# A change to a kernel

A Trainium2 kernel in raw Bass. Each change is traced through the code before it is run; then its result is given, and at the end why.

## The inputs

The reference program's inputs, by name, type and shape:

~~~text
L0_attn_x: float32 [8, 1024, 128]
L0_attn_Qw: float32 [128, 128]
L0_attn_Kw: float32 [128, 128]
L0_attn_Vw: float32 [128, 128]
L0_ffn_Wg: float32 [16, 128]
L0_ffn_bias_corr: float32 [16]
L0_ffn_W1: float32 [16, 64, 128]
L0_ffn_W2: float32 [16, 128, 64]
L0_ffn_Ws1: float32 [128, 128]
L0_ffn_Ws2: float32 [128, 128]
~~~

## The kernel

This version passes the check below. Parts that the changes do not touch are left out, as marked.

~~~python
from contextlib import ExitStack
import concourse.bass as bass
from concourse import mybir
F32 = mybir.dt.float32
F32R = mybir.dt.float32r
BF16 = mybir.dt.bfloat16
I32 = mybir.dt.int32
ALU = mybir.AluOpType
ACT = mybir.ActivationFunctionType
AX = mybir.AxisListType
P = 128
LN_EPS = 1e-5
# ... lines 13 to 21 left out
class FfnSems:
    def __init__(self, sem, tag):
# ... lines 24 to 26 left out
        self.shift_done = sem(tag + "shift_done")
        self.xn_done = sem(tag + "xn_done")
        self.xnT_done = sem(tag + "xnT_done")
        self.xf_done = sem(tag + "xf_done")
        self.xhi_done = sem(tag + "xhi_done")
        self.xlo_done = sem(tag + "xlo_done")
        self.lg_done = sem(tag + "lg_done")
        self.sig_done = sem(tag + "sig_done")
        self.route = sem(tag + "route")
# ... lines 36 to 44 stand in the diff
        self.oT_copied = sem(tag + "oT_copied")
        self.oTr_done = sem(tag + "oTr_done")
        self.res_done = sem(tag + "res_done")
class AttentionSems:
    def __init__(self, sem):
        self.stat = sem("a_stat")
        self.var_done = sem("a_var_done")
# ... lines 52 to 69 left out
def macaron_kernel(nc, x, Qw, Kw, Vw, Wg, bias_corr, W1, W2, Ws1, Ws2, out):
    B, S, D = x.shape
    E, I, _ = W1.shape
    NT = B * S // P
    TG = 4
    GT = TG * P
    NG = NT // TG
# ... lines 77 to 96 stand in the diff
        def sem(name):
            return ctx.enter_context(nc.semaphore(name))
        x_sb = sb("x_sb", [P, NT + PADT, D])
        w_raw = sb("w_raw", [P, 2 * NCH * P])
        w1_raw = w_raw[:, 0:NCH * P].rearrange("p (c n) -> p c n", n=P)
        w2_raw = w_raw[:, NCH * P:].rearrange("p (c n) -> p c n", n=P)
        qk_raw = sb("qk_raw", [P, 2, D])
        wg_raw = sb("wg_raw", [E, D])
        w1_hi = sb("w1_hi", [P, NCH, P], F32R)
        w1_lo = sb("w1_lo", [P, NCH, P], F32R)
        w2_hi = sb("w2_hi", [P, NCH, D], F32R)
        w2_lo = sb("w2_lo", [P, NCH, D], F32R)
        wgT = sb("wgT", [P, E])
        qkT = sb("qkT", [P, 2, P])
        m_hi = sb("m_hi", [P, P], F32R)
        m_f = sb("m_f", [P, P])
        m_lo = sb("m_lo", [P, P], F32R)
        vw = sb("vw", [P, D])
        bias_bc = sb("bias_bc", [P, E])
        ident = sb("ident", [P, P])
        identb = sb("identb", [P, P], BF16)
        maskb = sb("maskb", [P, P], BF16)
        earlier = sb("earlier", [P, TG, N_GRP, N_GRP])
        tick = sb("tick", [P, 1])
        neg_half = sb("neg_half", [P, QT])
        bn = sb("bn", [P, QT, 6])
        mv = sb("mv", [P, QT, 2])
# ... lines 124 to 130 stand in the diff
        inv = sb("inv", [P, TG, E])
        inv_u = sb("inv_u", [P, TG, E])
        inv_w = sb("inv_w", [P, TG, E])
        root = sb("root", [P, TG, E])
        choice = sb("choice", [P, TG, E])
        pair_hi = sb("pair_hi", [P, TG * N_GRP, 2])
        pair_lo = sb("pair_lo", [P, TG * N_GRP, 2])
# ... lines 138 to 144 left out
        masked = sb("masked", [P, TG, E])
        cand = sb("cand", [P, TG, E + 4])
        top8 = sb("top8", [P, TG, 8])
        wanted = sb("wanted", [P, TG, 8])
        marked = sb("marked", [P, TG, E + 4])
        chosen = sb("chosen", [P, TG, E])
# ... lines 151 to 158 stand in the diff
        g_hi = shared_r[:, 0:RING * GT].rearrange("p (r n) -> p r n", r=RING)
        g_lo = shared_r[:, RING * GT:].rearrange("p (r n) -> p r n", r=RING)
        oT = sb("oT", [P, GT])
        zn = sb("zn", [P, UN, QT, D])
        z_hi = sb("z_hi", [P, UN, S], F32R)
        z_lo = sb("z_lo", [P, UN, S], F32R)
        q_hi = shared_r[:, 0:UN * S].rearrange("p (u n) -> p u n", u=UN)
        q_lo = shared_r[:, UN * S:2 * UN * S].rearrange("p (u n) -> p u n", u=UN)
        nmax = sb("nmax", [P, UN, QT])
        rsum = sb("rsum", [P, UN, QT])
        rinv = sb("rinv", [P, 2, QT // 2])
# ... lines 170 to 183 stand in the diff
        u_ps = psum[:, 7, :]
        x_in = [sem(f"x_in{g}") for g in range(4)]
        x_rest = sem("x_rest")
        w1_in, w2_in, small_in = sem("w1_in"), sem("w2_in"), sem("small_in")
        const_done, self_done = sem("const_done"), sem("const_self")
        wt_done, wt_hi, wt_free = sem("wt_done"), sem("wt_hi"), sem("wt_free")
        m_done, m_copied, m_hi_done, m_ready = sem("m_done"), sem("m_copied"), sem("m_hi_done"), sem("m_ready")
        stored = sem("stored")
        FF = [FfnSems(sem, "f0_"), FfnSems(sem, "f1_")]
        AT = AttentionSems(sem)
        def wait(eng, s, value):
            if not (isinstance(value, int) and value <= 0):
                eng.wait_ge(s, value)
        block = ctx.enter_context(nc.Block())
        @block.sync
        def _(sp):
            for g in range(2):
                sp.dma_start(x_sb[:, TG * g:TG * (g + 1), :], x_v[:, TG * g:TG * (g + 1), :]).then_inc(x_in[g], 16)
            w1_rows = W1.rearrange("e i h -> (e i) h").rearrange("(c p) h -> p c h", p=P)
            sp.dma_start(w1_raw[:, 0:NC, :], w1_rows).then_inc(w1_in, 16)
            sp.dma_start(w1_raw[:, NC, :], Ws1).then_inc(w1_in, 16)
# ... lines 205 to 223 stand in the diff
            nc.gpsimd.affine_select(out=maskb[:], in_=maskb[:], compare_op=ALU.is_ge, fill=MASKED, base=0,
                                    pattern=[[-1, P]], channel_multiplier=1).then_inc(const_done, 1)
            nc.gpsimd.affine_select(out=earlier[:], in_=earlier[:], compare_op=ALU.is_gt, fill=0.0, base=0,
                                    pattern=[[0, TG], [1, N_GRP], [-1, N_GRP]], channel_multiplier=0).then_inc(const_done, 1)
            nc.gpsimd.memset(x_sb[:, NT:NT + PADT, :], 0.0).then_inc(const_done, 1)
            def inv_std(S_, n, tiles, readers=None):
                pool.wait_ge(S_.var_done, n + 1)
                if readers:
                    wait(pool, readers, n)
                nc.gpsimd.tensor_tensor(rstd[:, 0:tiles], mv[:, 0:tiles, 1], neg_half[:, 0:tiles],
                                        ALU.pow).then_inc(S_.rstd_done, 1)
            def ffn(F):
                def norm_root(g):
                    pool.wait_ge(F.wsum_done, g + 1)
                    wait(pool, F.scw_done, g)
                    nc.gpsimd.tensor_tensor(wroot[:], wsum[:], neg_half[:, 0:TG], ALU.pow).then_inc(F.norm_done, 1)
                def lo_part(m, j):
                    pool.wait_ge(F.sq_done, m + 1)
                    nc.gpsimd.tensor_tensor(g_lo[:, j % RING, :], g_f[:, j % RING, :], g_hi[:, j % RING, :].bitcast(F32),
                                            ALU.subtract).then_inc(F.glo_done, 1)
                def body(i, last):
                    for u in range(UN):
                        g = i * UN + u
                        for c in range(NCH):
                            j = u * NCH + c
# ... lines 249 to 262 stand in the diff
                with pool.Fori(1, NG // UN - 1) as i:
                    body(i, False)
                body(NG // UN - 1, True)
            ffn(FF[0])
            with pool.Fori(0, B + 1) as n:
                inv_std(AT, n, QT)
            ffn(FF[1])
        @block.scalar
        def _(sc):
            copy = lambda o, i, scale=1.0: nc.scalar.activation(o, i, ACT.Copy, scale=scale)
            sc.dma_start(w2_raw[:, 0:NC, :].rearrange("h c (j i) -> h (c j) i", i=I),
                         W2.rearrange("e h i -> h e i")).then_inc(w2_in, 16)
            sc.dma_start(w2_raw[:, NC, :], Ws2).then_inc(w2_in, 16)
            sc.dma_start(wg_raw[:], Wg).then_inc(small_in, 16)
            sc.dma_start(bias_bc[:], bias_corr.rearrange("(a e) -> a e", a=1).broadcast_to([P, E])).then_inc(small_in, 16)
            sc.dma_start(qk_raw[:, 0, :], Qw).then_inc(small_in, 16)
            sc.dma_start(qk_raw[:, 1, :], Kw).then_inc(small_in, 16)
            sc.dma_start(vw[:], Vw).then_inc(small_in, 16)
            def normalise(F, g):
                sc.wait_ge(F.shift_done, g + 1)
                wait(sc, F.xnT_done, g)
                for t in range(TG):
                    ins = nc.scalar.activation(xn[:, t, :], x_sb[:, bass.ds(g * TG + t, 1), :].rearrange("p t d -> p (t d)"),
                                               ACT.Identity, bias=shift[:, t:t + 1], scale=rstd[:, t:t + 1])
                ins.then_inc(F.xn_done, 1)
            sc.wait_ge(const_done, 5)
            copy(identb[:], ident[:]).then_inc(m_copied, 1)
            normalise(FF[0], 0)
            for w in range(5):
                sc.wait_ge(wt_done, w + 1)
                src = up_ps[w % 2]
                if w < 2:
                    copy(w1_hi[:, 4 * w:4 * w + 4, :].rearrange("p c n -> p (c n)"), src).then_inc(wt_hi, 1)
                elif w < 4:
                    copy(w2_hi[:, 4 * (w - 2):4 * (w - 2) + 4, :].rearrange("p c n -> p (c n)"), src).then_inc(wt_hi, 1)
                else:
                    copy(w1_hi[:, NC, :], src[:, 0:P])
                    copy(w2_hi[:, NC, :], src[:, P:2 * P])
                    copy(qkT[:].rearrange("p c n -> p (c n)"), src[:, 2 * P:4 * P]).then_inc(wt_hi, 1)
# ... lines 302 to 334 stand in the diff
                        for c in range(NCH):
                            j = u * NCH + c
                            if c == 0 and not (first and u == 0):
                                oT_copy(g - 1, 1 - u)
# ... lines 339 to 358 stand in the diff
                with sc.Fori(1, NG // UN - 1) as i:
                    body(i, False, False)
                body(NG // UN - 1, False, True)
                oT_copy(NG - 1, (NG - 1) % UN)
            def attention():
                A = AT
                def z_hi_copy(b, u, half):
                    sc.wait_ge(A.t_done, 2 * b + half + 1)
                    copy(z_hi[:, u, half * 512:half * 512 + 512], misc_ps).then_inc(A.zhi_done, 1)
                def q_hi_copy(b, u, half):
                    sc.wait_ge(A.q_done, 2 * b + half + 1)
                    copy(q_hi[:, u, half * 512:half * 512 + 512], misc_ps).then_inc(A.qhi_done, 1)
                def uT_copy(b, half):
                    sc.wait_ge(A.u_done, 2 * b + half + 1)
                    wait(sc, A.out_done, 2 * (b - 1) + half + 1)
                    copy(uT[:, half, :], u_ps).then_inc(A.uT_done, 1)
                def exp(b, t, u):
                    m = QT * b + t
                    sc.wait_ge(A.max_done, m + 1)
                    wait(sc, A.tp_done, m + 1 - PR)
# ... lines 379 to 381 left out
                def pT_copy(b, t):
                    m = QT * b + t
                    half, q0 = t // HQ, (t % HQ) * P
                    sc.wait_ge(A.tp_done, m + 1)
                    if t % HQ == 0:
                        wait(sc, A.u_done, 2 * (b - 1) + half + 1)
# ... lines 388 to 425 left out
        def _(v):
            tt = nc.vector.tensor_tensor
# ... lines 428 to 432 left out
            v.wait_ge(FF[0].stat, n_const)
            def lo_parts(w):
                v.wait_ge(wt_hi, w + 1)
                src = up_ps[w % 2]
                if w < 2:
                    cs = slice(4 * w, 4 * w + 4)
                    flat = lambda a: a[:, cs, :].rearrange("p c n -> p (c n)")
                    tt(flat(w1_lo), src, f32(flat(w1_hi)), ALU.subtract).then_inc(wt_free, 1)
                elif w < 4:
                    cs = slice(4 * (w - 2), 4 * (w - 2) + 4)
                    flat = lambda a: a[:, cs, :].rearrange("p c n -> p (c n)")
                    tt(flat(w2_lo), src, f32(flat(w2_hi)), ALU.subtract).then_inc(wt_free, 1)
                elif w == 4:
                    tt(w1_lo[:, NC, :], src[:, 0:P], f32(w1_hi[:, NC, :]), ALU.subtract)
                    tt(w2_lo[:, NC, :], src[:, P:2 * P], f32(w2_hi[:, NC, :]), ALU.subtract).then_inc(wt_free, 1)
            def carry():
                nc.vector.memset(tick[:], 0.0)
            def norm_stats(S_, n, tile0, tiles):
                for t in range(tiles):
                    nc.vector.bn_stats(bn[:, t, :], x_sb[:, bass.ds(tile0 + t, 1), :].rearrange("p t d -> p (t d)")).then_inc(S_.stat, 1)
            def norm_mean(S_, n, tiles, base):
                v.wait_ge(S_.stat, base + n * (2 * tiles) + tiles)
                carry()
                for t in range(tiles):
                    nc.vector.bn_aggr(mv[:, t, :], bn[:, t, :]).then_inc(S_.stat, 1)
            def norm_eps(S_, n, tiles, base):
                v.wait_ge(S_.stat, base + (n + 1) * (2 * tiles))
                nc.vector.tensor_scalar(mv[:, 0:tiles, 1], mv[:, 0:tiles, 1], LN_EPS, None, ALU.add).then_inc(S_.var_done, 1)
            def norm_apply(S_, n, tile0, tiles, dst, done):
                v.wait_ge(S_.rstd_done, n + 1)
                for t in range(tiles):
                    ins = nc.vector.tensor_scalar(dst[:, t, :], x_sb[:, bass.ds(tile0 + t, 1), :].rearrange("p t d -> p (t d)"),
                                                  mv[:, t, 0:1], rstd[:, t:t + 1], ALU.subtract, ALU.mult)
                ins.then_inc(done, 1)
            F0 = FF[0]
            def ffn(F, phase):
                base = n_const if phase == 0 else 0
                STEPS = (2, 7, 4, 6, 4, 4, 5, 5, 1, 0)
                N_ROUTE = sum(STEPS)
                def norm_shift(g):
                    v.wait_ge(F.rstd_done, g + 1)
                    wait(v, F.xn_done, g)
                    nc.vector.scalar_tensor_tensor(shift[:], mv[:, 0:TG, 0], -1.0, rstd[:, 0:TG],
                                                   ALU.mult, ALU.mult).then_inc(F.shift_done, 1)
                def norm(g):
                    norm_stats(F, g, g * TG, TG)
                    wait(v, F.shift_done, g)
                    norm_mean(F, g, TG, base)
                    norm_eps(F, g, TG, base)
# ... lines 482 to 488 stand in the diff
                    def do(ins):
                        ins.then_inc(F.route, 1)
                        at[1] += 1
                    def settled():
                        v.wait_ge(F.route, at[0] + at[1])
                    newton = (lambda: do(nc.vector.scalar_tensor_tensor(inv_u[:], inv[:], -0.5, score, ALU.mult, ALU.mult)),
                              lambda: do(tt(inv_w[:], inv_u[:], inv[:], ALU.mult)),
                              lambda: do(nc.vector.scalar_tensor_tensor(inv[:], inv_w[:], 1.5, inv[:], ALU.add, ALU.mult)))
                    if part == 0:
                        v.wait_ge(F.sig_done, g + 1)
                        wait(v, F.scw_done, g)
# ... lines 500 to 559 left out
                    if part == 7:
# ... lines 561 to 563 left out
                        do(nc.vector.scalar_tensor_tensor(chosen[:], marked[:, :, 0:E], PICKED, score, ALU.is_ge, ALU.mult))
                        do(nc.vector.scalar_tensor_tensor(chosen_root[:], marked[:, :, 0:E], PICKED, root[:], ALU.is_ge, ALU.mult))
                    if part == 8:
                        settled()
                        do(nc.vector.tensor_reduce(wsum[:], chosen[:], AX.X, ALU.add))
                        settled()
                        nc.vector.tensor_scalar(wsum[:], wsum[:], ROUTE_EPS, 1.0 / ROUTE_SCALE,
# ... lines 571 to 592 stand in the diff
                    nc.vector.scalar_tensor_tensor(xs, tr_ps, 0.5, xs, ALU.mult, ALU.add).then_inc(F.res_done, 1)
# ... lines 594 to 620 stand in the diff
                else:
                    v.wait_ge(AT.fin_done, 2 * B)
                norm(0)
                if phase == 0:
                    v.wait_ge(x_in[1], 16)
                norm(1)
                if phase == 0:
                    for w in range(5):
# ... lines 629 to 644 stand in the diff
                body(0, True, False)
                with v.Fori(1, NG // UN - 1) as i:
                    body(i, False, False)
                body(NG // UN - 1, False, True)
                residual(NG - 1)
            def attention():
                A = AT
                def z_lo_part(b, u, half):
                    v.wait_ge(A.zhi_done, 2 * b + half + 1)
                    cs = slice(half * 512, half * 512 + 512)
                    tt(z_lo[:, u, cs], misc_ps, f32(z_hi[:, u, cs]), ALU.subtract).then_inc(A.zlo_done, 1)
                def q_lo_part(b, u, half):
                    v.wait_ge(A.qhi_done, 2 * b + half + 1)
                    cs = slice(half * 512, half * 512 + 512)
                    tt(q_lo[:, u, cs], misc_ps, f32(q_hi[:, u, cs]), ALU.subtract).then_inc(A.qlo_done, 1)
                def row_max(b, t, u):
                    v.wait_ge(A.sc_done, QT * b + t + 1)
                    nc.vector.tensor_reduce(nmax[:, u, t:t + 1], sc_ps[t % 2][:, 0:(t + 1) * P], AX.X, ALU.max,
                                            negate=True).then_inc(A.max_done, 1)
                def norm(b, u):
                    wait(v, A.u_done, 2 * (b - 1))
                    norm_stats(A, b, b * QT, QT)
                    norm_mean(A, b, QT, 0)
                    norm_eps(A, b, QT, 0)
                    norm_apply(A, b, b * QT, QT, zn[:, u], A.zn_done)
                def finish(b, u, half):
                    v.wait_ge(A.exp_done, QT * b + HQ * (half + 1))
                    nc.vector.reciprocal(rinv[:, half, :], rsum[:, u, half * HQ:(half + 1) * HQ]).then_inc(A.rinv_done, 1)
                    v.wait_ge(A.rinv_done, 2 * b + half + 1)
                    v.wait_ge(A.out_done, 2 * b + half + 1)
                    for t in range(HQ):
                        xs = x_sb[:, bass.ds(b * QT + half * HQ + t, 1), :].rearrange("p t d -> p (t d)")
                        ins = nc.vector.scalar_tensor_tensor(xs, misc_ps[:, t * P:(t + 1) * P], rinv[:, half, t:t + 1], xs,
                                                             ALU.mult, ALU.add)
                    ins.then_inc(A.fin_done, 1)
# ... lines 680 to 699 left out
                v.wait_ge(FF[0].res_done, NG)
# ... lines 701 to 713 left out
        def _(pe):
            mm = nc.tensor.matmul
            def split3(out_, l_hi, l_lo, r_hi, r_lo, start=True, stop=True):
                mm(out_, l_hi, r_hi, start=start, stop=False)
                mm(out_, l_hi, r_lo, start=False, stop=False)
                return mm(out_, l_lo, r_hi, start=False, stop=stop)
            pe.wait_ge(const_done, 5)
            pe.wait_ge(w1_in, 32)
            for w in range(6):
# ... lines 723 to 732 left out
                elif w < 4:
                    srcs = [w2_raw[:, 4 * (w - 2) + c, :] for c in range(4)]
                elif w == 4:
                    srcs = [w1_raw[:, NC, :], w2_raw[:, NC, :], qk_raw[:, 0, :], qk_raw[:, 1, :]]
                else:
                    srcs = []
                    nc.tensor.transpose(dst[:, 0:E], wg_raw[:], ident[0:E, 0:E]).then_inc(wt_done, 1)
                for c, src in enumerate(srcs):
                    ins = nc.tensor.transpose(dst[:, c * P:(c + 1) * P], src, ident[:])
# ... lines 742 to 748 stand in the diff
            def ffn(F):
# ... lines 750 to 780 stand in the diff
                        wait(pe, F.oT_copied, g - 1)
                    split3(o_ps[u], w2_hi[:, c, :], w2_lo[:, c, :], g_hi[:, j % RING, :], g_lo[:, j % RING, :],
                           start=(c == 0), stop=(c == NCH - 1)).then_inc(F.down_done, 1)
                def o_transpose(g, copied):
                    pe.wait_ge(F.oT_copied, g + 1)
                    pe.wait_ge(F.xf_done, copied)
                    wait(pe, F.res_done, g)
                    for t in range(TG):
                        ins = nc.tensor.transpose(tr_ps[:, t * P:(t + 1) * P], oT[:, t * P:(t + 1) * P], ident[:])
                    ins.then_inc(F.oTr_done, 1)
                def body(i, first, last):
                    for u in range(UN):
                        g = i * UN + u
                        for c in range(NCH):
# ... lines 795 to 825 stand in the diff
                    if half == 0:
                        pe.wait_ge(A.zn_done, b + 1)
                        wait(pe, A.fin_done, 2 * (b - 1))
                        wait(pe, A.qlo_done, 2 * b)
                    else:
                        pe.wait_ge(A.zlo_done, 2 * b + 1)
                    for t in range(HQ):
                        ins = nc.tensor.transpose(misc_ps[:, t * P:(t + 1) * P], zn[:, u, half * HQ + t, :], ident[:])
                    ins.then_inc(A.t_done, 1)
                def q_product(b, u, half):
# ... lines 836 to 840 left out
                    split3(misc_ps, m_hi[:], m_lo[:], z_hi[:, u, cs], z_lo[:, u, cs]).then_inc(A.q_done, 1)
                def score(b, t, u):
                    if t % HQ == 0:
                        pe.wait_ge(A.qlo_done, 2 * b + t // HQ + 1)
                    wait(pe, A.exp_done, QT * b + t - 1)
# ... lines 846 to 848 left out
                    for c0 in range(0, w, 512):
                        c1 = min(c0 + 512, w)
                        ins = split3(dst[:, c0:c1], q_hi[:, u, qs], q_lo[:, u, qs], z_hi[:, u, c0:c1], z_lo[:, u, c0:c1],
                                     stop=(c1 < w))
                    mm(dst[:, t * P:w], identb[:], maskb[:], start=False, stop=True).then_inc(A.sc_done, 1)
                def prob_transpose(b, t):
                    m = QT * b + t
                    pe.wait_ge(A.exp_done, m + 1)
                    wait(pe, A.pT_done, m)
                    for k in range(t + 1):
                        ins = nc.tensor.transpose(tp_ps[:, k * P:(k + 1) * P], prob[:, t % PR, k * P:(k + 1) * P], ident[:])
                    ins.then_inc(A.tp_done, 1)
                def mix(b, u, half, k0, k1):
                    last = (half + 1) * HQ
                    if k0 == 0:
                        pe.wait_ge(A.pT_done, QT * b + last)
                        wait(pe, A.uT_done, 2 * b + half)
                    for k in range(k0, k1):
                        q0 = max(0, k - half * HQ) * P
                        ins = mm(u_ps[:, q0:], zn[:, u, k, :], pT[half][:, k, q0:], start=(k == 0), stop=(k == last - 1))
                    if k1 == last:
                        ins.then_inc(A.u_done, 1)
                def values(b, half):
                    pe.wait_ge(A.uT_done, 2 * b + half + 1)
                    if half == 0:
                        wait(pe, A.qlo_done, min(2 * b + 4, 2 * B + 1) if isinstance(b, int) else 2 * b + 4)
                    else:
                        pe.wait_ge(A.fin_done, 2 * b + 1)
                    for t in range(HQ):
                        ins = mm(misc_ps[:, t * P:(t + 1) * P], uT[:, half, t * P:(t + 1) * P], vw[:], start=True, stop=True)
# ... lines 879 to 926 left out
def kernel(**inputs):
# ... lines 928 to 937 left out
    shape = inputs["L0_attn_x"].shape
# ... lines 939 to 942 left out
~~~

## The check

Each version is built for the chip and then run in the instruction-level simulator with its race detector on. The run must end, and the outputs must be finite and agree with the reference within bounds. A version can fail by a data race, a semaphore race, a deadlock, NaN or inf, wrong values, a read of memory that it has not written, or a refusal by the build. The simulator fills memory that was never written with NaN and refuses most reads of bytes that still belong to an earlier tile. The race detector takes semaphore waits and drains, with what follows from them, as order. Queue order serves between TensorE's matmuls and transposes, except in the row-tile case below; on another engine it does not order a compute instruction's write after an earlier compute instruction's read, whatever the distance. It also counts as data races, when nothing orders them, two engines on one PSUM bank and 32-partition quadrant, reads included; two matmuls from different row tiles of one tiling mode into one bank and quadrant; and two Pool instructions in which different Q7 cores both read or both write the same 16 partitions, the cores being counted from each operand's start partition. A wait on an engine's compute instruction covers its earlier compute instructions. Most reads of SBUF or PSUM bytes last written under another tensor's name are refused, padding included.

## Change 1, to the kernel above

~~~diff
--- before.py
+++ after.py
@@ -36,9 +36,12 @@
         self.wsum_done = sem(tag + "wsum_done")
         self.norm_done = sem(tag + "norm_done")
         self.scw_done = sem(tag + "scw_done")
+        self.scwT_done = sem(tag + "scwT_done")
+        self.wT_done = sem(tag + "wT_done")
+        self.w_stored = sem(tag + "w_stored")
+        self.w_loaded = sem(tag + "w_loaded")
         self.up_done = sem(tag + "up_done")
         self.s_done = sem(tag + "s_done")
-        self.sT_done = sem(tag + "sT_done")
         self.sq_done = sem(tag + "sq_done")
         self.glo_done = sem(tag + "glo_done")
         self.down_done = sem(tag + "down_done")
@@ -77,20 +80,19 @@
     F = E * I + Ws1.shape[0]
     NCH = F // P
     NC = E * I // P
-    TH = 3
-    FT = F // TH
-    NU = TG * TH
-    XE = F // I
     QT = S // P
     EG = E // N_GRP
     UN = 2
-    AHEAD = 3
+    AHEAD = 4
+    HB = 3
     RING = 6
+    PREP = 4
     PR = 4
     PADT = QT
-    assert D == P and Ws1.shape[0] == P and (NCH * UN) % RING == 0 and NG % UN == 0 and FT % P == 0
+    assert D == P and Ws1.shape[0] == P and NCH * UN % RING == 0 and NCH * UN % HB == 0 and NG % UN == 0 and PADT >= 2 * TG
     x_v = x.rearrange("b (t p) d -> p (b t) d", p=P)
     out_v = out.rearrange("b (t p) d -> p (b t) d", p=P)
+    scratch = nc.dram_tensor("scratch", [2, NG, E, GT], F32, kind="Internal").ap()
     with ExitStack() as ctx:
         def sb(name, shape, dt=F32):
             return ctx.enter_context(nc.sbuf_tensor(name, shape, dt))
@@ -124,7 +126,7 @@
         rstd = sb("rstd", [P, QT])
         shift = sb("shift", [P, TG])
         xn = sb("xn", [P, TG, D])
-        x_f = sb("x_f", [P, GT])
+        x_f = sb("x_f", [P, UN, GT])
         x_hi = sb("x_hi", [P, UN, GT], F32R)
         x_lo = sb("x_lo", [P, UN, GT], F32R)
         scores = sb("scores", [P, UN, TG, E])
@@ -151,8 +153,10 @@
         wsum = sb("wsum", [P, TG])
         chosen_root = sb("chosen_root", [P, TG, E])
         wroot = sb("wroot", [P, TG])
-        scw = sb("scw", [P, UN, TG, XE])
-        s_sb = sb("s_sb", [P, UN, TG, F])
+        scw = sb("scw", [P, TG, E])
+        wT = sb("wT", [E, GT])
+        wb = sb("wb", [P, UN, NC, GT])
+        s_sb = sb("s_sb", [P, HB, GT])
         shared = sb("shared", [P, PR * S])
         shared_r = sb("shared_r", [P, 2 * RING * GT], F32R)
         g_f = shared[:, 0:RING * GT].rearrange("p (r n) -> p r n", r=RING)
@@ -170,14 +174,14 @@
         prob = shared[:].rearrange("p (r n) -> p r n", r=PR)
         HQ = QT // 2
         pT = [w_raw[:, 0:HQ * HQ * P].rearrange("p (k q) -> p k q", k=HQ),
-              s_sb[:, 1].rearrange("p t f -> p (t f)")[:, 0:QT * HQ * P].rearrange("p (k q) -> p k q", k=QT)]
-        uT = sb("uT", [P, 2, HQ * P])
+              wb[:, 1].rearrange("p c n -> p (c n)")[:, 0:QT * HQ * P].rearrange("p (k q) -> p k q", k=QT)]
+        uT = s_sb[:, 0:2, :]
         psum = ctx.enter_context(nc.psum_tensor("psum", [P, 8, 512], F32))
-        up_ps = [psum[:, 0, :], psum[:, 1, :]]
-        sT_ps = [psum[:, 2, :], psum[:, 3, :]]
-        o_ps = [psum[:, 4, :], psum[:, 5, :]]
-        tr_ps = psum[:, 6, :]
-        lg_ps = psum[:, 7, :]
+        up_ps = [psum[:, b, :] for b in range(HB)]
+        o_ps = [psum[:, 3, :], psum[:, 4, :]]
+        tr_ps = psum[:, 5, :]
+        lg_ps = psum[:, 6, :]
+        wT_ps = psum[:, 7, :]
         sc_ps = [psum[:, 0:2, :].rearrange("p a n -> p (a n)"), psum[:, 2:4, :].rearrange("p a n -> p (a n)")]
         tp_ps = psum[:, 4:6, :].rearrange("p a n -> p (a n)")
         misc_ps = psum[:, 6, :]
@@ -205,19 +209,42 @@
             for g in range(2, 4):
                 sp.dma_start(x_sb[:, TG * g:TG * (g + 1), :], x_v[:, TG * g:TG * (g + 1), :]).then_inc(x_in[g], 16)
             sp.dma_start(x_sb[:, 4 * TG:NT, :], x_v[:, 4 * TG:NT, :]).then_inc(x_rest, 16)
-            def store(g):
-                sp.wait_ge(FF[1].res_done, g + 1)
-                sp.dma_start(out_v[:, bass.ds(g * TG, TG), :], x_sb[:, bass.ds(g * TG, TG), :]).then_inc(stored, 16)
-            with sp.Fori(0, NG) as g:
-                store(g)
+            def ffn(phase):
+                F = FF[phase]
+                def spread(n, u):
+                    sp.wait_ge(F.wT_done, n + 1)
+                    row = scratch[phase, bass.ds(n, 1)].rearrange("n e t -> (n e) t")
+                    sp.dma_start(row, wT[:]).then_inc(F.w_stored, 16)
+                    sp.wait_ge(F.w_stored, 16 * (n + 1))
+                    if not (isinstance(n, int) and n < 2):
+                        sp.wait_ge(F.s_done, NCH * (n - 1) + 1)
+                    for e in range(P // I):
+                        src = scratch[phase, bass.ds(n, 1)].rearrange("n (c e) t -> (n e) c t", e=P // I)[e:e + 1]
+                        sp.dma_start(wb[e * I:(e + 1) * I, u], src.broadcast_to([I, NC, GT])).then_inc(F.w_loaded, 16)
+                def store(g):
+                    sp.wait_ge(F.res_done, g + 1)
+                    sp.dma_start(out_v[:, bass.ds(g * TG, TG), :], x_sb[:, bass.ds(g * TG, TG), :]).then_inc(stored, 16)
+                for n in range(2 * UN):
+                    spread(n, n % UN)
+                    if phase == 1 and n == 2 * UN - 1:
+                        store(n - 3)
+                with sp.Fori(2, NG // UN) as i:
+                    for u in range(UN):
+                        spread(i * UN + u, u)
+                        if phase == 1:
+                            store(i * UN + u - 3)
+                if phase == 1:
+                    for g in range(NG - 3, NG):
+                        store(g)
+            ffn(0)
+            ffn(1)
             sp.wait_ge(stored, 16 * NG)
         @block.gpsimd
         def _(pool):
             nc.gpsimd.memset(ident[:], 0.0).then_inc(self_done, 1)
             nc.gpsimd.memset(maskb[:], 0.0).then_inc(self_done, 1)
             nc.gpsimd.memset(earlier[:], 1.0).then_inc(self_done, 1)
-            nc.gpsimd.memset(neg_half[:], -0.5)
-            nc.gpsimd.memset(scw[:], 1.0).then_inc(const_done, 1)
+            nc.gpsimd.memset(neg_half[:], -0.5).then_inc(const_done, 1)
             pool.wait_ge(self_done, 3)
             nc.gpsimd.affine_select(out=ident[:], in_=ident[:], compare_op=ALU.not_equal, fill=1.0, base=0,
                                     pattern=[[-1, P]], channel_multiplier=1).then_inc(const_done, 1)
@@ -249,14 +276,13 @@
                             if not (last and j + AHEAD >= UN * NCH):
                                 lo_part(i * (UN * NCH) + j + AHEAD, (j + AHEAD) % (UN * NCH))
                             if c == 2 and not last:
-                                inv_std(F, g + 3, TG, F.xn_done)
-                            if c == 7 and not last:
-                                norm_root(g + 2)
-                inv_std(F, 0, TG)
-                inv_std(F, 1, TG, F.xn_done)
-                norm_root(0)
-                inv_std(F, 2, TG, F.xn_done)
-                norm_root(1)
+                                inv_std(F, g + PREP, TG, F.xn_done)
+                            if c == 8 and not last:
+                                norm_root(g + 3)
+                for n in range(PREP):
+                    inv_std(F, n, TG, F.xn_done)
+                    if n < 3:
+                        norm_root(n)
                 for m in range(AHEAD):
                     lo_part(m, m)
                 body(0, False)
@@ -302,33 +328,37 @@
             sc.wait_ge(wt_done, 6)
             copy(wgT[:], up_ps[1][:, 0:E]).then_inc(wt_hi, 1)
             sc.wait_ge(m_done, 1)
-            copy(m_f[:], sT_ps[0][:, 0:P], scale=float(D) ** -0.5).then_inc(m_copied, 1)
+            copy(m_f[:], up_ps[2][:, 0:P], scale=float(D) ** -0.5).then_inc(m_copied, 1)
             sc.wait_ge(m_copied, 2)
             copy(m_hi[:], m_f[:]).then_inc(m_hi_done, 1)
             def ffn(F, phase):
-                def x_copy(g):
+                def x_copy(g, u):
                     sc.wait_ge(F.xnT_done, g + 1)
-                    wait(sc, F.xlo_done, g)
-                    wait(sc, F.lg_done, g)
-                    copy(x_f[:], tr_ps).then_inc(F.xf_done, 1)
+                    wait(sc, F.xlo_done, g - 1)
+                    wait(sc, F.lg_done, g - 1)
+                    copy(x_f[:, u, :], tr_ps).then_inc(F.xf_done, 1)
                 def x_hi_copy(g, u):
                     sc.wait_ge(F.xf_done, g + 1)
-                    wait(sc, F.up_done, NU * (g - 1))
-                    copy(x_hi[:, u, :], x_f[:]).then_inc(F.xhi_done, 1)
+                    wait(sc, F.up_done, NCH * (g - 1))
+                    copy(x_hi[:, u, :], x_f[:, u, :]).then_inc(F.xhi_done, 1)
                 def sigmoid(g, u):
                     sc.wait_ge(F.lg_done, g + 1)
                     wait(sc, F.scw_done, g - 1)
                     nc.scalar.activation(scores[:, u].rearrange("p t e -> p (t e)"), lg_ps[:, 0:TG * E],
                                          ACT.Sigmoid).then_inc(F.sig_done, 1)
+                def wT_copy(g):
+                    sc.wait_ge(F.scwT_done, g + 1)
+                    wait(sc, F.w_stored, 16 * g)
+                    copy(wT[:], wT_ps[0:E, :]).then_inc(F.wT_done, 1)
                 def oT_copy(g, u):
                     sc.wait_ge(F.down_done, NCH * (g + 1))
                     wait(sc, F.oTr_done, g)
                     copy(oT[:], o_ps[u]).then_inc(F.oT_copied, 1)
                 def square(m, j):
-                    sc.wait_ge(F.sT_done, m + 1)
+                    sc.wait_ge(F.s_done, m + 1)
                     wait(sc, F.down_done, m + 1 - RING)
-                    nc.scalar.activation(g_hi[:, j % RING, :], sT_ps[j % 2], ACT.Square)
-                    nc.scalar.activation(g_f[:, j % RING, :], sT_ps[j % 2], ACT.Square).then_inc(F.sq_done, 1)
+                    nc.scalar.activation(g_hi[:, j % RING, :], s_sb[:, j % HB, :], ACT.Square)
+                    nc.scalar.activation(g_f[:, j % RING, :], s_sb[:, j % HB, :], ACT.Square).then_inc(F.sq_done, 1)
                 def body(i, first, last):
                     for u in range(UN):
                         g = i * UN + u
@@ -339,20 +369,25 @@
                             if not (last and j + AHEAD >= UN * NCH):
                                 square(i * (UN * NCH) + j + AHEAD, (j + AHEAD) % (UN * NCH))
                             if c == 0 and not last:
+                                sigmoid(g + 3, 1 - u)
+                            if c == 1 and not last:
+                                wT_copy(g + 2)
+                            if c == 4 and not last:
                                 x_hi_copy(g + 2, u)
-                            if c == 4 and not last:
-                                normalise(F, g + 3)
-                            if c == 6 and not last:
-                                x_copy(g + 3)
-                            if c == 8 and not last:
-                                sigmoid(g + 3, 1 - u)
-                for g in range(3):
-                    if phase == 1 or g > 0:
-                        normalise(F, g)
-                    x_copy(g)
-                    if g < 2:
-                        x_hi_copy(g, g)
-                    sigmoid(g, g % UN)
+                            if c == 5 and not last:
+                                normalise(F, g + PREP)
+                            if c == 7 and not last:
+                                x_copy(g + PREP, u)
+                for n in range(PREP):
+                    if phase == 1 or n > 0:
+                        normalise(F, n)
+                    x_copy(n, n % UN)
+                    if n < 2:
+                        x_hi_copy(n, n)
+                    if n < 3:
+                        sigmoid(n, n % UN)
+                    if 1 <= n <= 2:
+                        wT_copy(n - 1)
                 for m in range(AHEAD):
                     square(m, m)
                 body(0, True, False)
@@ -482,7 +517,7 @@
                     norm_shift(g)
                 def x_lo_part(g, u):
                     v.wait_ge(F.xhi_done, g + 1)
-                    tt(x_lo[:, u, :], x_f[:], f32(x_hi[:, u, :]), ALU.subtract).then_inc(F.xlo_done, 1)
+                    tt(x_lo[:, u, :], x_f[:, u, :], f32(x_hi[:, u, :]), ALU.subtract).then_inc(F.xlo_done, 1)
                 def route(g, u, part):
                     at = [g * N_ROUTE, sum(STEPS[:part])]
                     score = scores[:, u]
@@ -571,22 +606,21 @@
                                                 ALU.add, ALU.mult).then_inc(F.wsum_done, 1)
                     if part == 9:
                         v.wait_ge(F.norm_done, g + 1)
-                        wait(v, F.s_done, NU * (g - 1))
-                        tt(scw[:, u, :, 0:E], chosen_root[:], wroot[:].unsqueeze(2).to_broadcast([P, TG, E]),
+                        wait(v, F.scwT_done, g)
+                        tt(scw[:], chosen_root[:], wroot[:].unsqueeze(2).to_broadcast([P, TG, E]),
                            ALU.mult).then_inc(F.scw_done, 1)
                     assert at[1] == sum(STEPS[:part + 1])
-                def gate(g, j, u):
-                    third, t = divmod(j, TG)
-                    if j == 0:
-                        v.wait_ge(F.scw_done, g + 1)
-                        wait(v, F.sT_done, NCH * (g - 1))
-                    v.wait_ge(F.up_done, NU * g + j + 1)
-                    e = FT // I
-                    wide = lambda a: a.rearrange("p (e i) -> p e i", i=I)
-                    nc.vector.scalar_tensor_tensor(
-                        wide(s_sb[:, u, t, third * FT:(third + 1) * FT]), wide(up_ps[j % 2][:, 0:FT]), 0.0,
-                        scw[:, u, t, third * e:(third + 1) * e].unsqueeze(2).to_broadcast([P, e, I]),
-                        ALU.max, ALU.mult).then_inc(F.s_done, 1)
+                def gate(g, c, m, j, u):
+                    if c == 0:
+                        v.wait_ge(F.w_loaded, 32 * (g + 1))
+                    v.wait_ge(F.up_done, m + 1)
+                    wait(v, F.sq_done, m + 1 - HB)
+                    s_, h_ = s_sb[:, j % HB, :], up_ps[j % HB]
+                    if c < NC:
+                        ins = nc.vector.scalar_tensor_tensor(s_, h_, 0.0, wb[:, u, c, :], ALU.max, ALU.mult)
+                    else:
+                        ins = nc.vector.tensor_scalar(s_, h_, 0.0, None, ALU.max)
+                    ins.then_inc(F.s_done, 1)
                 def residual(g):
                     v.wait_ge(F.oTr_done, g + 1)
                     xs = x_sb[:, bass.ds(g * TG, TG), :].rearrange("p t d -> p (t d)")
@@ -594,27 +628,31 @@
                 def body(i, first, last):
                     for u in range(UN):
                         g = i * UN + u
-                        for j in range(NU):
-                            if not (last and u == UN - 1):
-                                gate(g + 1, j, 1 - u)
+                        for c in range(NCH):
+                            j = u * NCH + c
+                            m = i * (UN * NCH) + j
+                            if j + AHEAD < UN * NCH:
+                                gate(g + (c + AHEAD) // NCH, (c + AHEAD) % NCH, m + AHEAD, j + AHEAD, (j + AHEAD) // NCH)
+                            elif not last:
+                                gate(g + 1, (c + AHEAD) % NCH, m + AHEAD, (j + AHEAD) % (UN * NCH), 0)
                             if not last:
-                                if j == 0:
+                                if c == 0:
+                                    route(g + 2, u, 9)
+                                    if phase == 0 and first and u == 0:
+                                        v.wait_ge(x_rest, 16)
+                                    norm_stats(F, g + PREP, (g + PREP) * TG, TG)
+                                if c == 1:
+                                    wait(v, F.shift_done, g + PREP)
+                                    norm_mean(F, g + PREP, TG, base)
+                                if c == 2:
+                                    norm_eps(F, g + PREP, TG, base)
+                                if c == 4:
+                                    norm_shift(g + PREP)
+                                if c == 5:
                                     x_lo_part(g + 2, u)
-                                    if phase == 0 and first:
-                                        v.wait_ge(x_in[3] if u == 0 else x_rest, 16)
-                                    norm_stats(F, g + 3, (g + 3) * TG, TG)
-                                if j == 1:
-                                    wait(v, F.shift_done, g + 3)
-                                    norm_mean(F, g + 3, TG, base)
-                                if j == 2:
-                                    norm_eps(F, g + 3, TG, base)
-                                if j == 4:
-                                    norm_shift(g + 3)
-                                if 1 <= j <= 9:
-                                    route(g + 2, u, j - 1)
-                                if j == 11:
-                                    route(g + 2, u, 9)
-                            if j == 6 and not (first and u == 0):
+                                for part in ((), (0,), (1,), (2,), (3,), (4,), (5,), (6, 7), (8,))[c]:
+                                    route(g + 3, 1 - u, part)
+                            if c == 4 and not (first and u == 0):
                                 residual(g - 1)
                 if phase == 0:
                     v.wait_ge(x_in[0], 16)
@@ -629,16 +667,21 @@
                         lo_parts(w)
                     v.wait_ge(small_in, 16 * 5)
                 x_lo_part(0, 0)
-                for part in range(10):
-                    route(0, 0, part)
-                x_lo_part(1, 1)
                 if phase == 0:
                     v.wait_ge(x_in[2], 16)
                 norm(2)
+                x_lo_part(1, 1)
+                for part in range(10):
+                    route(0, 0, part)
+                if phase == 0:
+                    v.wait_ge(x_in[3], 16)
+                norm(3)
                 for part in range(10):
                     route(1, 1, part)
-                for j in range(NU):
-                    gate(0, j, 0)
+                for part in range(9):
+                    route(2, 0, part)
+                for c in range(AHEAD):
+                    gate(0, c, c, c, 0)
                 if phase == 0:
                     v.wait_ge(m_hi_done, 1)
                     tt(m_lo[:], m_f[:], f32(m_hi[:]), ALU.subtract).then_inc(m_ready, 1)
@@ -742,7 +785,7 @@
                 if srcs:
                     ins.then_inc(wt_done, 1)
             pe.wait_ge(wt_hi, 5)
-            mm(sT_ps[0][:, 0:P], qkT[:, 0, :], qkT[:, 1, :], start=True, stop=True).then_inc(m_done, 1)
+            mm(up_ps[2][:, 0:P], qkT[:, 0, :], qkT[:, 1, :], start=True, stop=True).then_inc(m_done, 1)
             pe.wait_ge(wt_hi, 6)
             pe.wait_ge(wt_free, 5)
             pe.wait_ge(m_copied, 2)
@@ -750,31 +793,27 @@
                 def xn_transpose(g):
                     pe.wait_ge(F.xn_done, g + 1)
                     wait(pe, F.xf_done, g)
-                    wait(pe, F.res_done, g - 3)
+                    wait(pe, F.res_done, g - PREP)
                     for t in range(TG):
                         ins = nc.tensor.transpose(tr_ps[:, t * P:(t + 1) * P], xn[:, t, :], ident[:])
                     ins.then_inc(F.xnT_done, 1)
-                def logits(g):
+                def logits(g, u):
                     pe.wait_ge(F.xf_done, g + 1)
                     wait(pe, F.sig_done, g)
                     for t in range(TG):
-                        ins = mm(lg_ps[:, t * E:(t + 1) * E], x_f[:, t * P:(t + 1) * P], wgT[:], start=True, stop=True)
+                        ins = mm(lg_ps[:, t * E:(t + 1) * E], x_f[:, u, t * P:(t + 1) * P], wgT[:], start=True, stop=True)
                     ins.then_inc(F.lg_done, 1)
-                def up(g, j, u):
-                    third, t = divmod(j, TG)
-                    if j == 0:
+                def w_transpose(g):
+                    pe.wait_ge(F.scw_done, g + 1)
+                    wait(pe, F.wT_done, g)
+                    for t in range(TG):
+                        ins = nc.tensor.transpose(wT_ps[0:E, t * P:(t + 1) * P], scw[:, t, :], ident[:])
+                    ins.then_inc(F.scwT_done, 1)
+                def up(g, c, m, j, u):
+                    if c == 0:
                         pe.wait_ge(F.xlo_done, g + 1)
-                    wait(pe, F.s_done, NU * g + j - 1)
-                    ts, fs = slice(t * P, (t + 1) * P), slice(third * FT, (third + 1) * FT)
-                    split3(up_ps[j % 2][:, 0:FT], x_hi[:, u, ts], x_lo[:, u, ts],
-                           w1_hi[:].rearrange("p c n -> p (c n)")[:, fs],
-                           w1_lo[:].rearrange("p c n -> p (c n)")[:, fs]).then_inc(F.up_done, 1)
-                def s_transpose(g, c, m, j, u):
-                    pe.wait_ge(F.s_done, NU * g + TG * (c // (FT // P) + 1))
-                    wait(pe, F.sq_done, m - 1)
-                    for t in range(TG):
-                        ins = nc.tensor.transpose(sT_ps[j % 2][:, t * P:(t + 1) * P], s_sb[:, u, t, c * P:(c + 1) * P], ident[:])
-                    ins.then_inc(F.sT_done, 1)
+                    wait(pe, F.s_done, m + 1 - HB)
+                    split3(up_ps[j % HB], w1_hi[:, c, :], w1_lo[:, c, :], x_hi[:, u, :], x_lo[:, u, :]).then_inc(F.up_done, 1)
                 def down(g, c, m, j, u):
                     pe.wait_ge(F.glo_done, m + 1)
                     if c == 0:
@@ -795,31 +834,32 @@
                             j = u * NCH + c
                             m = i * (UN * NCH) + j
                             if j + AHEAD < UN * NCH:
-                                s_transpose(g + (c + AHEAD) // NCH, (c + AHEAD) % NCH, m + AHEAD, j + AHEAD, (j + AHEAD) // NCH)
+                                up(g + (c + AHEAD) // NCH, (c + AHEAD) % NCH, m + AHEAD, j + AHEAD, (j + AHEAD) // NCH)
                             elif not last:
-                                s_transpose(g + 1, (c + AHEAD) % NCH, m + AHEAD, (j + AHEAD) % (UN * NCH), 0)
+                                up(g + 1, (c + AHEAD) % NCH, m + AHEAD, (j + AHEAD) % (UN * NCH), 0)
+                            if c == 1 and not last:
+                                w_transpose(g + 2)
+                            if c == 3 and not (first and u == 0):
+                                o_transpose(g - 1, NG + 2 if last else g + PREP)
                             if c == 6 and not last:
-                                xn_transpose(g + 3)
+                                xn_transpose(g + PREP)
                             if c == 8 and not last:
-                                logits(g + 3)
-                            if c == 4 and not (first and u == 0):
-                                o_transpose(g - 1, NG + 1 if last else g + 3)
-                            if not (last and u == UN - 1):
-                                for n in range(NU * c // NCH, NU * (c + 1) // NCH):
-                                    up(g + 1, n, 1 - u)
+                                logits(g + PREP, u)
                             down(g, c, m, j, u)
-                for g in range(3):
-                    xn_transpose(g)
-                    logits(g)
-                for n in range(NU):
-                    up(0, n, 0)
+                for n in range(PREP):
+                    xn_transpose(n)
+                    if n > 0:
+                        logits(n - 1, (n - 1) % UN)
+                    if 1 <= n <= 2:
+                        w_transpose(n - 1)
                 for c in range(AHEAD):
-                    s_transpose(0, c, c, c, 0)
+                    up(0, c, c, c, 0)
+                logits(PREP - 1, (PREP - 1) % UN)
                 body(0, True, False)
                 with pe.Fori(1, NG // UN - 1) as i:
                     body(i, False, False)
                 body(NG // UN - 1, False, True)
-                o_transpose(NG - 1, NG + 1)
+                o_transpose(NG - 1, NG + 2)
             def attention():
                 A = AT
                 def z_transpose(b, u, half):
~~~

### Trace

1. The diff, hunk by hunk.
- Semaphores: adds `scwT_done`, `wT_done`, `w_stored`, `w_loaded`; drops `sT_done`.
- Constants: `AHEAD` 3 to 4, `HB = 3`, `PREP = 4`; adds the DRAM tensor `scratch`.
- SBUF: `x_f` gets two slots, `scw` shrinks, `wT` and `wb` are new, `s_sb` is [P, 3, GT]. `pT[1]` aliases `wb[:, 1]`, and `uT` aliases `s_sb[:, 0:2]`.
- PSUM: `up_ps` banks 0-2, `o_ps` 3-4, `tr_ps` 5, `lg_ps` 6, `wT_ps` 7.
- SP: `spread` sends `wT` to `scratch` and back into `wb`; `store` is interleaved.
- Pool: the `scw` memset goes and `neg_half` carries its increment; new prologue loop; `inv_std(g + PREP)`, `norm_root(g + 3)`.
- Scalar: `x_copy` with a slot, `wT_copy`, `square` from `s_sb`, new prologue and body order.
- Vector: route part 9, `gate` per chunk, new prologue and body order.
- PE: the product goes into `up_ps[2]`; `w_transpose`; `up` per chunk; new prologue.

2. Sizes. `gate` waits `w_loaded` for `32 * (g + 1)`, and `spread` increments 16 for each of `P // I` parts, so the counts agree for I = 64. FT % P == 0 with TH = 3 and w covering 4 + 4 chunks gives NC = 8 and NCH = 9. `wb[:, 1]` holds 8 * 512 = 4096 values and `pT[1]` takes 8 * 4 * 128 = 4096. `uT` is two slots of 512. These fit. SBUF per partition before: 36864 + 4096 + 576 + 2048 = 43584 bytes; after: 6144 + 256 + 2048 + 32768 + 4096 = 45312. Growth is 1728 bytes; the total depends on B and on left-out tensors, so it cannot be formed.

3. `const_done`. PE and Scalar wait for 5. Increments now: `neg_half`, `ident`, `maskb`, `earlier`, the pad of `x_sb`: 5. Closed.

4. `x_f` slots. Does `x_copy(g + 4, u)` overwrite group g + 2's data early? It waits `xlo_done` for g + 3, which counts `x_lo_part(g + 2)`, and `lg_done` for g + 3, which counts `logits(g + 2)`. The Scalar read in `x_hi_copy` precedes `x_lo_part` through `xhi_done`. Closed by `wait(sc, F.xlo_done, g - 1)`.

5. `tr_ps`, bank 5. In a middle trip PE runs `o_transpose(g - 1, g + PREP)` at c = 3; xf count g + 4 means `x_copy(g + 3)` has read the bank. `xn_transpose(g + 4)` at c = 6 waits `res_done` for g, which is `residual(g - 1)` at Vector's c = 4. In the last trip NG + 2 copies exist (4 + NG - 2). Closed.

6. Pad. The last `norm_stats` is group NG + 1, tiles up to NT + 7; PADT = 8. Closed.

7. Pool prologue. The new issue order on Pool is, from
`for n in range(PREP): inv_std(F, n, TG, F.xn_done)` and `if n < 3: norm_root(n)`:
inv_std(0), norm_root(0), inv_std(1), norm_root(1), inv_std(2), norm_root(2), inv_std(3).
The removed order was inv_std(0), inv_std(1), norm_root(0), inv_std(2), norm_root(1). So `norm_root(0)` has moved in front of `inv_std(1)`. Is `wsum_done` reachable by then?

8. Vector prologue, in order: `norm(0)`, `norm(1)`, `lo_parts`, `x_lo_part(0, 0)`, `norm(2)`, `x_lo_part(1, 1)`, then route(0, 0, 0..9), then `norm(3)`, route(1, ..), route(2, ..).
`norm(0)`: stats, mean, eps give `var_done` = 1; Pool's inv_std(0) gives `rstd_done` = 1; `norm_shift(0)` gives `shift_done` = 1. Scalar's `normalise(FF[0], 0)` gives `xn_done` = 1.
`norm(1)`: `wait(v, F.shift_done, 1)` passes, `norm_eps` gives `var_done` = 2. The closing `norm_shift(1)` executes `v.wait_ge(F.rstd_done, 2)`.

9. Who raises `rstd_done` to 2? Only `inv_std`, on Pool, second call. Pool is at `norm_root(0)`, whose first line is `pool.wait_ge(F.wsum_done, g + 1)`, that is `wsum_done` >= 1. Pool executes its stream in order, so inv_std(1) is not reached before that wait passes.

10. Who raises `wsum_done`? Route part 8 carries `.then_inc(F.wsum_done, 1)`, on Vector. The first such call is route(0, 0, 8), after `norm(1)` and also after `norm(2)`. Vector stands in `norm(1)` at `rstd_done` >= 2. The left-out lines 500-559 belong to `route` parts and run no sooner. Could `norm(1)` skip its shift? The hunk at 482 shows `norm_shift(g)` as the last line of `norm`, so it is called.
The cycle is closed: Vector waits for Pool's inv_std(1), Pool waits for Vector's route(0, 0, 8). Moving further down does not help: norm(2) would need inv_std(2) before route(0) too. No DMA and no other engine increments either semaphore.

11. The others at that point. PE's `xn_transpose(1)` waits `xn_done` >= 2; Scalar's `normalise(F, 1)` waits `shift_done` >= 2, which `norm_shift(1)` would give. SP waits `wT_done` >= 1. All stand still behind the pair.

12. Remaining places, briefly. `spread(n, u)` for n >= 2 waits `s_done` for 9(n - 1) + 1, past the last gate of group n - 2, so `wb` slot reuse is ordered. `gate` waits `sq_done` for m - 2, freeing slot m % 3; `up` waits `s_done` for m - 2, freeing the bank. `wT_copy` waits `w_stored` for 16g before rewriting `wT`. Bank 2 for the product is read by the `m_f` copy before `m_copied` = 2, which PE awaits before `up`. Aliases in attention: Vector enters after `FF[0].res_done` = NG, and phase 1 starts after `fin_done` = 2B, so `wb` and `s_sb` are free each time. None of these fails.

13. Weighing. The cycle of steps 7 to 10 lies in the FFN prologue of phase 0, comes on every schedule, and precedes every gate, up and spread. The accesses reached before it are the constants, loads, weight preparation, group 0 normalisation and group 1's `norm` up to `norm_eps`, where no fault was found. The forecast is that the kernel hangs, with Vector in `norm_shift(1)` and Pool in `norm_root(0)`.

Verdict before the run: it deadlocks (chance of passing: 3 in 100).

### Result

The version deadlocked.

~~~text
DeadlockException: Deadlock detected!
simulate(): machine quiescent with 26 timeline(s) still parked — deadlock:
  core 0 I-2082: parked on SemWait { wait: SyncWait { sync_type: semaphore, id: 120, ant_name: Some("f0_rstd_done"), wait_mode: sem_ge_imm, wait_value: Some(2), wait_reg: None }, receive_overhead_ns: 11 }
  core 0 I-276: parked on SemWait { wait: SyncWait { sync_type: semaphore, id: 130, ant_name: Some("f0_wsum_done"), wait_mode: sem_ge_imm, wait_value: Some(1), wait_reg: None }, receive_overhead_ns: 35 }
  core 0 I-4665: parked on SemWait { wait: SyncWait { sync_type: semaphore, id: 112, ant_name: Some("wt_free"), wait_mode: sem_ge_imm, wait_value: Some(1), wait_reg: None }, receive_overhead_ns: 29 }
  core 0 I-60: parked on SemWait { wait: SyncWait { sync_type: semaphore, id: 134, ant_name: Some("f0_wT_done"), wait_mode: sem_ge_imm, wait_value: Some(1), wait_reg: None }, receive_overhead_ns: 0 }
  core 0 I-717: parked on SemWait { wait: SyncWait { sync_type: semaphore, id: 110, ant_name: Some("wt_done"), wait_mode: sem_ge_imm, wait_value: Some(3), wait_reg: None }, receive_overhead_ns: 8 }
[cut]
~~~

## Trying a fix

Steps 9 and 10 found the ring: `f0_rstd_done` >= 2 is Vector's `norm_shift(1)`, `f0_wsum_done` >= 1 Pool's `norm_root(0)`. The message is cut. One slip remains: `logits(0)` stands behind `xn_transpose(1)`, which needs Scalar past `sigmoid(0)`; as a precaution `spread` also waits for `w_loaded`.

~~~diff
--- before.py
+++ after.py
@@ -217,4 +217,5 @@
                     sp.dma_start(row, wT[:]).then_inc(F.w_stored, 16)
                     sp.wait_ge(F.w_stored, 16 * (n + 1))
+                    wait(sp, F.w_loaded, 32 * n)
                     if not (isinstance(n, int) and n < 2):
                         sp.wait_ge(F.s_done, NCH * (n - 1) + 1)
@@ -282,6 +283,7 @@
                 for n in range(PREP):
                     inv_std(F, n, TG, F.xn_done)
-                    if n < 3:
-                        norm_root(n)
+                    if n >= 2:
+                        norm_root(n - 2)
+                norm_root(2)
                 for m in range(AHEAD):
                     lo_part(m, m)
@@ -849,6 +851,6 @@
                 for n in range(PREP):
                     xn_transpose(n)
-                    if n > 0:
-                        logits(n - 1, (n - 1) % UN)
+                    if n < PREP - 1:
+                        logits(n, n % UN)
                     if 1 <= n <= 2:
                         w_transpose(n - 1)
~~~

Pool now follows Vector: three `inv_std` calls, root 0, `inv_std(3)`, roots 1 and 2. PE gives `lg_done` = 1 before it needs `xn_done` = 2. SP starts group n's loads only after `w_loaded` = 32n, so `gate(0)` cannot count `spread(1)`. Counts per group stay the same and no memory is added. The loop bodies, never reached so far, and the left-out lines could still hide a race, but the recount of their waits found no cycle. Chance of passing: 80 in 100.

The patched version passed the check.

The run confirms that the patched prologues end and that the outputs agree; it was not run on a chip. The Pool hunk cures the ring. No run tested the PE hunk alone, so its need rests on the code, not on a run. From n = 2 on the SP wait repeats order that the `s_done` wait already gives. The change itself is kept.

## Why change 1 failed

The rule: on an in-order engine, a wait must not stand before an instruction that the producer of the awaited count needs before it can raise that count. Before the change, Pool ran `inv_std` for groups 0 and 1 ahead of `norm_root(0)`, and Vector ran route for group 0 before `norm(2)`.

The PE prologue breaks the same rule: by the code, Scalar's `sigmoid(0)` would wait for `logits(0)`, queued behind `xn_transpose(1)`, which needs `normalise(F, 1)` after that sigmoid. The removed loop ran `logits(g)` straight after `xn_transpose(g)`.

A chip would hang too: the Trainium skill's page on debugging hangs names an unsatisfiable set of semaphore waits as a cause.

The trace in hindsight. The forecast of the trace was right, by the true cause: steps 7 to 10 decided it.

Step 11 is false: "PE's `xn_transpose(1)` waits `xn_done` >= 2; Scalar's `normalise(F, 1)` waits `shift_done` >= 2". `lo_parts` comes after `norm(1)`, so weight preparation stalls first: the message shows `wt_free` 1 (likely PE) and `wt_done` 3 (likely Scalar). Its SP wait, `wT_done` 1, is confirmed.

Step 13 is false in counting "weight preparation" among what is reached before the cycle; it stops part-way.

Step 12's list passed over the PE prologue and so missed the second cycle, `xn_transpose(1)` ahead of `logits(0)`. The patched version does not have that cycle, though no run showed it as a fault.

To carry over. When a prologue of per-group calls is folded into one loop, write out each engine's new order of waits and increments for every group of the prologue (here Vector's `norm(2)` also needs `inv_std(2)` before route for group 0), and check that none waits for something another engine produces only after a later call in the same stream. After finding one cycle, check the other engines' prologues as well.
